# A change to a kernel

A Trainium2 kernel in raw Bass. Each change is traced through the code before it is run; then its result is given, and at the end why.

## The inputs

From the reference program:

~~~python
kernel_name = 'mk_hybrid_d1_jaxref_r8_91c56b'
~~~

The reference program's inputs, by name, type and shape:

~~~text
L0_attn_a_x: float32 [16, 256, 128]
L0_attn_a_W_attn: float32 [128, 384]
L0_attn_a_W_proj: float32 [128, 128]
L0_attn_b_W_in: float32 [128, 512]
L0_attn_b_conv_w: float32 [4, 1, 256]
L0_attn_b_conv_b: float32 [256]
L0_attn_b_W_x: float32 [256, 96]
L0_attn_b_W_dt: float32 [64, 256]
L0_attn_b_b_dt: float32 [256]
L0_attn_b_A_log: float32 [256, 16]
L0_attn_b_D: float32 [256]
L0_attn_b_W_out: float32 [256, 128]
L0_ffn_w_freq_real: float32 [128, 128]
L0_ffn_w_freq_imag: float32 [128, 128]
L0_ffn_bias: float32 [128]
~~~

## The kernel

This version passes the check below. Parts that the changes do not touch are left out, as marked.

~~~python
from contextlib import ExitStack
import numpy as np
import concourse.bass as bass
from concourse import mybir
F32 = mybir.dt.float32
BF16 = mybir.dt.bfloat16
ALU = mybir.AluOpType
ACT = mybir.ActivationFunctionType
AX = mybir.AxisListType
P = 128
B, T, C = 16, 256, 128
TT = T // P
NH, HS, NL = 16, 8, 64
NP = NH // 2
POOLED = T // NL
NITER = 6
ZC = NL + HS
VC = HS + 1
DI, DT = 256, 2
# ... lines 20 to 28 stand in the diff
LN_MOST = 2.0 ** 62
TAB = {}
_at = 0
for _name, _n in (("ident", P), ("halfsum", P), ("cos", P), ("sin", P), ("nsin", P), ("icos", P),
                  ("insin", P), ("headmask", NH), ("part1", 1), ("part2", 1), ("eps", 1), ("one", 1)):
    TAB[_name] = (_at, _at + _n)
    _at += _n
TABW = _at
def shape_tables():
    tab = np.zeros((P, TABW), np.float32)
    p = np.arange(P)
    angle = 2 * np.pi * (np.outer(p, p) % C) / C
    def put(name, a):
        tab[:, TAB[name][0]:TAB[name][1]] = a
# ... lines 43 to 58 left out
class Link:
    def __init__(self, sem, per_batch):
        self.sem, self.per_batch = sem, per_batch
    def start(self, b):
        self.base, self.n = b * self.per_batch, 0
    def __call__(self, eng, ins):
        self.n += 1
        ins.then_inc(self.sem, 1)
        eng.wait_ge(self.sem, self.base + self.n)
def hybrid_layer_kernel(nc, x, W_attn, W_proj, W_in, conv_w, conv_b, W_x, W_dt, b_dt, A_log, D, W_out,
                        w_re, w_im, bias, tab, pick, out):
    ctx = ExitStack()
    with ctx:
# ... lines 72 to 99 left out
        xin = sb("xin", [P, TT, C])
        a_xn = sb("a_xn", [P, TT, C])
# ... lines 102 to 168 left out
        PS = ctx.enter_context(nc.psum_tensor("PS", [P, 8, 512], F32))
        names = """weights_in tables_in x_in xres_in x_out
            pick_cast expA negA_ready convw_ready wx3_ready filled zeros_ready fT_ps fT_sb ffnM_ps ffnM_sb
            a_xn_ready a_xT_ps a_xT_ready v_ps v_ready qk_ps qk_ready qz_ready kz_ready lm_ready
            K_ps K_sub K_exp K_ready N_ps N_max N_exp NT_ps NT_act NT_dve nv_ps w_ready
            cs_ps Y0_ps YZ_ready L_ps L_sub L_exp LT_ps LT_act LT_dve
            heads_go sq_ps A_ready M_ready H_ready cube_ps zp_ready
            y_ps y_ready yT_ps yT_ready proj_ps x1_ready x1b_ready f_xn_ready f_xT_ps f_xT_ready f_ps x2_ready
            m_xn_ready m_xT_ps m_xT_ready conv_ps conv_out res_ps res_out gate_exp gate_cut gate_ready u_ready
            dlr_ps dlr_ready bc_ps bc_hi bc_ready dt_ps abs_read max_ready sp_ready delta_ready du_ready uD_ready sres_ready x2b_ready
            b_ps c_ps c_ready dA_ready dBu_ready h_ready hc_ready hs_ready y_acc ym_ready out_ps x3_ready x3b_ready
            g_xn_ready g_xT_ps g_xT_ready g_ps x4_ready""".split()
        S = {n: sem(n) for n in names}
        var_ready = [sem(f"var_ready{n}") for n in range(4)]
        rs0_ready = [sem(f"rs0_ready{n}") for n in range(4)]
        dve_link = [Link(sem(f"dve_link{n}"), k) for n, k in enumerate(DVE_LINKS)]
        act_link = [Link(sem(f"act_link{n}"), k) for n, k in enumerate(ACT_LINKS)]
        NW = 15
        block = ctx.enter_context(nc.Block())
        def pipeline(eng, *stages):
            def turn_of_loop(i, lowest, highest):
                for slot in range(SLOTS):
# ... lines 191 to 201 stand in the diff
        @block.sync
        def _(sp):
            def tokens(ap, b):
                return ap[bass.ds(b, 1), :, :].rearrange("b (t p) c -> p (b t) c", p=P)
            def load_x(b):
                sp.dma_start(xin[:, :, :], tokens(x, b)).then_inc(S["x_in"], 16)
            def load_residual(b):
                sp.dma_start(xres[:, :, :], tokens(x, b)).then_inc(S["xres_in"], 16)
            def store(b):
                sp.wait_ge(S["x4_ready"], b + 1)
                sp.dma_start(tokens(out, b), x4[:, :, :]).then_inc(S["x_out"], 16)
            sp.dma_start(tb[:, :], tab).then_inc(S["tables_in"], 16)
            load_x(0)
            sp.dma_start(wqkv[:, :], W_attn).then_inc(S["weights_in"], 16)
# ... lines 216 to 234 left out
            def turn_of_loop(i, with_store):
                if not isinstance(i, int) or i < B + 1:
                    if not isinstance(i, int) or i > 1:
                        sp.wait_ge(S["x1_ready"], i - 1)
                    if not isinstance(i, int) or i > 3:
                        sp.wait_ge(S["x_out"], 16 * (i - 3))
                    if not isinstance(i, int) or i > 0:
                        load_residual(i - 1)
                if not isinstance(i, int) or i < B - 1:
                    sp.wait_ge(S["a_xn_ready"], i + 1)
                    load_x(i + 1)
                if with_store:
                    store(i - 3)
            for i in range(4):
                turn_of_loop(i, i == 3)
            with sp.Fori(4, B - 1) as i:
                turn_of_loop(i, True)
            for i in range(B - 1, B + 3):
                turn_of_loop(i, True)
            sp.wait_ge(S["x_out"], 16 * B)
        @block.tensor
        def _(pe):
# ... lines 257 to 272 left out
            def turn(src, bank, done):
                for t in range(TT):
                    mm = pe.transpose(bank[:, t * P:(t + 1) * P], src[:, t, :], ident)
                mm.then_inc(done, 1)
            def project(xT, w, bank, done):
                for t in range(TT):
                    mm = pe.matmul(bank[:, t * C:(t + 1) * C], xT[:, t * P:(t + 1) * P], w,
                                   start=True, stop=True)
                mm.then_inc(done, 1)
            def by_head(bank, lhs, rhs, c0, done):
                order = [(s, 4 * s + p) for p in range(4) for s in range(2)]
                order += [(1 - s, 4 * s + p) for p in range(4) for s in range(2)]
                pe.sem_inc(S["heads_go"], 1)
                for s, q in order:
                    h = slice(s * NL, (s + 1) * NL)
                    mm = pe.matmul(pairs(bank)[h, q, c0:ZC], lhs[h, q, 0:NL], rhs[h, q, c0:ZC],
# ... lines 289 to 312 stand in the diff
                        pe.wait_ge(S["NT_act"], 2 * b + 1)
                        pe.wait_ge(S["NT_dve"], 2 * b + 1)
                    for p in range(4):
                        q = 8 * h + 2 * p
# ... lines 317 to 324 stand in the diff
                            mm = pe.transpose(PS[:, t, p * P:(p + 1) * P], EN[:, p, t * P:(t + 1) * P], ident)
                        mm.then_inc(S["NT_ps"], 1)
                if slot == 9:
                    pe.wait_ge(S["K_ready"], b + 1)
                    pe.wait_ge(S["NT_dve"], 2 * b + 2)
                    pe.matmul(PS[:, 1, :], const("halfsum"), Kw[:, :, 0:NL], start=True, stop=True
                              ).then_inc(S["cs_ps"], 1)
                    pe.wait_ge(S["NT_act"], 2 * b + 2)
                    for p in range(NP):
                        for t in range(TT):
                            mm = pe.matmul(PS[:, 0, p * 2 * VC:(p + 1) * 2 * VC], ENT[:, t, p, :],
                                           v1[:, t, 2 * p:2 * p + 2, :], start=(t == 0), stop=(t == TT - 1))
                    mm.then_inc(S["nv_ps"], 1)
# ... lines 338 to 345 stand in the diff
                    else:
                        pe.wait_ge(S["LT_act"], 2 * b + 1)
                        pe.wait_ge(S["LT_dve"], 2 * b + 1)
                    for t in range(TT):
# ... lines 350 to 357 stand in the diff
                            mm = pe.transpose(PS[:, t, p * P:(p + 1) * P],
                                              EL[:, t, 2 * p:2 * p + 2, :], ident)
                        mm.then_inc(S["LT_ps"], 1)
            def inverse(b, slot):
                j, cube = slot // 2, slot % 2
                if j < NITER and not cube:
                    pe.wait_ge(S["YZ_ready"], b * NITER + j + 1)
                    if j == 0 and (not isinstance(b, int) or b > 0):
                        pe.wait_ge(S["x2_ready"], b)
                    by_head(2, Yz, Yz, 0, S["sq_ps"])
                if j < NITER and cube:
                    pe.wait_ge(S["M_ready"], b * NITER + j + 1)
                    by_head(2, Az, Mr, NL if j == NITER - 1 else 0, S["cube_ps"])
                if slot == 12:
                    pe.wait_ge(S["zp_ready"], b + 1)
                    pe.wait_ge(S["LT_act"], 2 * b + 2)
                    pe.wait_ge(S["LT_dve"], 2 * b + 2)
                    for t in range(TT):
                        for p in range(NP):
                            at = (t * NP + p) * 2 * VC
                            mm = pe.matmul(PS[:, 2, at:at + 2 * VC], ELT[:, t, p, :], zp[:, p, :],
                                           start=True, stop=True)
                    mm.then_inc(S["y_ps"], 1)
                if slot == 13:
                    pe.wait_ge(S["y_ready"], b + 1)
                    turn(yat[:, :, :, :].rearrange("p t h d -> p t (h d)"), PS[:, 3, :], S["yT_ps"])
# ... lines 384 to 428 stand in the diff
                                       start=True, stop=True)
                    mm.then_inc(S["dt_ps"], 1)
            def sums(b, slot):
                k = NU - 1 if slot == 11 else UNIT_AT.get(slot, 0) - 1
                if k >= 0:
                    pe.wait_ge(S["hs_ready"], b * NU + k + 1)
                    pe.matmul(PS[:, 7, :], ident, hs[:, k % 2, :, :], start=(k == 0), stop=(k == NU - 1)
                              ).then_inc(S["y_acc"], 1)
            def scans(b, slot):
                if slot in UNIT_AT:
                    k = UNIT_AT[slot]
                    if k == 0:
                        pe.wait_ge(S["bc_ready"], b + 1)
                        if not isinstance(b, int) or b > 0:
# ... lines 443 to 462 left out
                if slot == 15:
                    pe.wait_ge(S["g_xn_ready"], b + 1)
                    turn(g_xn, PS[:, 6, :], S["g_xT_ps"])
# ... lines 466 to 468 left out
            pipeline(pe, (1, inverse), (3, scans), (0, softmaxes), (2, inner), (3, sums))
        @block.scalar
        def _(act):
# ... lines 472 to 474 left out
            def first_rstd(b, n):
                act.wait_ge(var_ready[n], b + 1)
                act_link[n](act, act.activation(rs[n][:, 0, :], mv[n][:, :, 1], ACT.Ln, bias=const("eps")))
                act.activation(rs[n][:, 1, :], rs[n][:, 0, :], ACT.Exp, scale=-0.5).then_inc(rs0_ready[n], 1)
            act.wait_ge(S["weights_in"], 16 * NW)
            act.wait_ge(S["tables_in"], 16)
            act.activation(negA[:, :, :], negA[:, :, :], ACT.Exp).then_inc(S["expA"], 1)
            act.wait_ge(S["expA"], 1)
            act.activation(negA[:, :, :], negA[:, :, :], ACT.Copy, scale=-1.0).then_inc(S["negA_ready"], 1)
            act.activation(pick_s[:, :, :], pick_f[:, :].rearrange("p (n m) -> p n m", m=P), ACT.Copy
                           ).then_inc(S["pick_cast"], 1)
            act.wait_ge(S["fT_ps"], 1)
            copy(fT[:, :, :], PS[:, 0, 0:2 * P].rearrange("p (a m) -> p a m", m=P)).then_inc(S["fT_sb"], 1)
            act.wait_ge(S["ffnM_ps"], 1)
# ... lines 489 to 525 stand in the diff
            def inverse(b, slot):
                j, cube = slot // 2, slot % 2
                if slot == 0:
                    act_link[1].start(b)
                if j < NITER and not cube:
                    act.wait_ge(S["sq_ps"], b * NITER + j + 1)
                    copy(Az[:, :, :], pairs(2)[:, :, 0:ZC]).then_inc(S["A_ready"], 1)
                if slot == 13:
                    act.wait_ge(S["yT_ps"], b + 1)
# ... lines 535 to 541 stand in the diff
                bank, link = PS[:, 4, :], act_link[2]
# ... lines 543 to 583 stand in the diff
                                   ).then_inc(S["sp_ready"], 1)
            def copy_c(b, slot):
                if slot == 0:
                    act_link[3].start(b)
                if slot in UNIT_AT:
                    k = UNIT_AT[slot]
                    if k >= 2:
                        act.wait_ge(S["hs_ready"], b * NU + k - 1)
                    act.wait_ge(S["c_ps"], b * NU + k + 1)
                    copy(c_sb[:, k % 2, :, :], PS[:, 6, :].rearrange("p (n t) -> p n t", t=T)
                         ).then_inc(S["c_ready"], 1)
                if slot == 0:
                    decay(b, 0)
                if slot == 13:
                    first_rstd(b, 3)
                if slot == 15:
                    act.wait_ge(S["g_xT_ps"], b + 1)
                    copy(g_xT[:, :], PS[:, 6, 0:T]).then_inc(S["g_xT_ready"], 1)
            def decay(b, k):
                if k == 0:
                    act.wait_ge(S["delta_ready"], b + 1)
                if k >= 2:
                    act.wait_ge(S["h_ready"], b * NU + k - 1)
                for d in range(DT):
                    for n in range(NQ):
                        ins = act.activation(dA[:, k % 2, d, n, 1:T], delta[:, d, 1:T], ACT.Exp,
                                             scale=negA[:, d, NQ * k + n:NQ * k + n + 1])
                ins.then_inc(S["dA_ready"], 1)
# ... lines 612 to 618 stand in the diff
            pool.memset(dA[:, :, :, :, :], 0.0)
            pool.memset(xpT[:, :], 0.0)
            pool.memset(v1[:, :, :, :], 1.0).then_inc(S["filled"], 1)
            pool.wait_ge(S["filled"], 1)
            pool.memset(zp[0:NL, :, HS], YS)
            pool.memset(zp[NL:P, :, VC + HS], YS).then_inc(S["zeros_ready"], 1)
            def biased(b, dst, src, ready, done):
                pool.wait_ge(ready, b + 1)
# ... lines 627 to 633 stand in the diff
                                       ).then_inc(S["kz_ready"], 1)
            def inverse(b, slot):
# ... lines 636 to 646 stand in the diff
                                       ).then_inc(S["delta_ready"], 1)
# ... lines 648 to 654 stand in the diff
                                       ).then_inc(S["sres_ready"], 1)
            def scans(b, slot):
                if slot in UNIT_AT:
                    k = UNIT_AT[slot]
                    pool.wait_ge(S["h_ready"], b * NU + k + 1)
                    pool.wait_ge(S["c_ready"], b * NU + k + 1)
                    pool.tensor_tensor(hc[:, :, :, :].rearrange("p d n t -> p d (n t)"),
                                       hst[:, k % 2, :, :, :].rearrange("p d n t -> p d (n t)"),
                                       c_sb[:, k % 2, :, :].rearrange("p n t -> p (n t)").unsqueeze(1)
                                       .broadcast_to([P, DT, NQ * T]), ALU.mult).then_inc(S["hc_ready"], 1)
                    pool.wait_ge(S["hc_ready"], b * NU + k + 1)
                    if k >= 2:
                        pool.wait_ge(S["y_acc"], b * NU + k - 1)
                    pool.tensor_tensor(hs[:, k % 2, :, :], hc[:, :, 0, :], hc[:, :, 1, :], ALU.add
# ... lines 669 to 674 left out
            pipeline(pool, (1, inverse), (3, scans), (2, inner), (0, softmaxes))
        @block.vector
        def _(dve):
# ... lines 678 to 687 left out
            def statistics(n, src):
                for t in range(TT):
                    ins = dve.bn_stats(st[n][:, t, :], src[:, t, :])
                dve_link[n](dve, ins)
                dve.memset(pause[:, :], 0.0)
                for t in range(TT):
                    ins = dve.bn_aggr(mv[n][:, t, :], st[n][:, t, :])
                ins.then_inc(var_ready[n], 1)
            def normalise(b, n, src, dst, done):
                link, r = dve_link[n], rs[n]
                dve.wait_ge(rs0_ready[n], b + 1)
                link(dve, dve.tensor_tensor(r[:, 2, :], r[:, 1, :], r[:, 1, :], ALU.mult))
                link(dve, dve.scalar_tensor_tensor(out=r[:, 3, :], in0=mv[n][:, :, 1], scalar=EPS,
                                                   in1=r[:, 2, :], op0=ALU.add, op1=ALU.mult))
                link(dve, dve.tensor_scalar(r[:, 2, :], r[:, 3, :], -0.5, 1.5, ALU.mult, ALU.add))
                link(dve, dve.tensor_tensor(r[:, 3, :], r[:, 2, :], r[:, 1, :], ALU.mult))
                for t in range(TT):
                    ins = dve.tensor_scalar(dst[:, t, :], src[:, t, :], mv[n][:, t, 0:1], r[:, 3, t:t + 1],
                                            ALU.subtract, ALU.mult)
                ins.then_inc(done, 1)
            def spread(ap, n):
                return ap.unsqueeze(2).broadcast_to([ap.shape[0], ap.shape[1], n])
# ... lines 710 to 729 stand in the diff
                                      AX.X, ALU.add).then_inc(S["lm_ready"], 1)
                    dve.wait_ge(S["lm_ready"], b + 1)
# ... lines 732 to 757 stand in the diff
                if slot == 9:
                    dve.wait_ge(S["cs_ps"], b + 1)
                    link(dve, dve.tensor_reduce(den[:, :], PS[:, 1, :].rearrange("p (q m) -> p q m", m=NL),
                                                AX.X, ALU.max))
                    dve.reciprocal(rden[:, :], den[:, :])
                    dve.wait_ge(S["nv_ps"], b + 1)
                    nv = PS[:, 0, 0:NP * 2 * VC].rearrange("p (q c) -> p q c", c=2 * VC)
                    for s in range(2):
                        h = slice(s * NL, (s + 1) * NL)
                        ins = dve.reciprocal(rsumN[h, :], nv[h, :, s * VC + HS])
                    link(dve, ins)
                    for s in range(2):
                        h = slice(s * NL, (s + 1) * NL)
                        ins = dve.tensor_tensor(Kw[h, :, NL:ZC], nv[h, :, s * VC:s * VC + HS],
                                                spread(rsumN[h, :], HS), ALU.mult)
                    ins.then_inc(S["w_ready"], 1)
                if slot == 10:
                    dve.wait_ge(S["Y0_ps"], b + 1)
                    if not isinstance(b, int) or b > 0:
# ... lines 777 to 791 stand in the diff
            def inverse(b, slot):
                j, cube, last = slot // 2, slot % 2, slot // 2 == NITER - 1
                c0 = NL if last else 0
                if slot == 0:
                    dve_link[1].start(b)
                    dve.wait_ge(S["YZ_ready"], b * NITER + 1)
                if j < NITER and not cube:
                    dve.wait_ge(S["A_ready"], b * NITER + j + 1)
                    if j > 0:
                        dve.wait_ge(S["YZ_ready"], b * NITER + j + 1)
                    for dst, part, ready in ((Mr, -1.0 / 7.0, "M_ready"), (Hz, -15.0 / 13.0, "H_ready")):
                        dve.scalar_tensor_tensor(out=dst[:, :, c0:ZC], in0=Az[:, :, c0:ZC], scalar=part / YS,
                                                 in1=Yz[:, :, c0:ZC], op0=ALU.mult, op1=ALU.add
                                                 ).then_inc(S[ready], 1)
# ... lines 806 to 817 left out
                                                 in1=pairs(2)[:, :, 0:ZC], op0=ALU.mult, op1=ALU.add
                                                 ).then_inc(S["YZ_ready"], 1)
                if slot == 12:
                    dve.wait_ge(S["y_ps"], b + 1)
                    yp = PS[:, 2, 0:TT * NH * VC].rearrange("p (t c) -> p t c", c=VC)
                    dve_link[1](dve, dve.reciprocal(rsumL[:, :], yp[:, :, HS]))
                    dve.tensor_tensor(yat[:, :, :, :].rearrange("p t h d -> p (t h) d"), yp[:, :, 0:HS],
                                      spread(rsumL[:, :], HS), ALU.mult).then_inc(S["y_ready"], 1)
                if slot == 14:
                    dve.wait_ge(S["proj_ps"], b + 1)
                    dve.wait_ge(S["xres_in"], 16 * b + 16)
                    add_rows(x1, xres, PS[:, 2, :], S["x1_ready"])
                    dve.wait_ge(S["x1_ready"], b + 1)
# ... lines 831 to 837 stand in the diff
            def inner(b, slot):
                bank, link = PS[:, 4, :], dve_link[2]
                if slot == 0:
                    link.start(b)
                    dve.wait_ge(S["x2_ready"], b + 1)
# ... lines 843 to 875 stand in the diff
                    dve.wait_ge(S["x2b_ready"], b + 1)
            def scans(b, slot):
                link = dve_link[3]
                if slot == 0:
                    link.start(b)
                    dve.wait_ge(S["du_ready"], b + 1)
                if slot in UNIT_AT:
                    k = UNIT_AT[slot]
                    dve.wait_ge(S["b_ps"], b * NU + k + 1)
                    if k >= 2:
                        dve.wait_ge(S["h_ready"], b * NU + k - 1)
                    dve.tensor_tensor(dBu[:, k % 2, :, :, :],
                                      PS[:, 5, :].rearrange("p (n t) -> p n t", t=T).unsqueeze(1)
# ... lines 889 to 899 left out
                if slot == 12:
# ... lines 901 to 903 left out
                    link(dve, dve.tensor_tensor(ysum[:, :, :], uD[:, :, :],
                                                PS[:, 7, :].rearrange("p (d t) -> p d t", t=T), ALU.add))
                    dve.tensor_tensor(ym[:, :, :], ysum[:, :, :], sres[:, :, :], ALU.mult
                                      ).then_inc(S["ym_ready"], 1)
                if slot == 13:
                    dve.wait_ge(S["out_ps"], b + 1)
                    add_rows(x3, x2b, PS[:, 5, :], S["x3_ready"])
                    dve.wait_ge(S["x3_ready"], b + 1)
                    statistics(3, x3)
                if slot == 14:
                    normalise(b, 3, x3, g_xn, S["g_xn_ready"])
                if slot == 16:
                    dve.wait_ge(S["g_ps"], b + 1)
                    dve.wait_ge(S["x3b_ready"], b + 1)
# ... lines 918 to 924 stand in the diff
        'L0_attn_b_D', 'L0_attn_b_W_out', 'L0_ffn_w_freq_real', 'L0_ffn_w_freq_imag', 'L0_ffn_bias']
def kernel(**inputs):
    import numpy as _np
    import concourse.bacc as _bacc
    from concourse import mybir as _mybir
    from concourse.bass_utils import run_bass_kernel_spmd as _run
    nc = _bacc.Bacc("TRN2", target_bir_lowering=False, num_devices=1)
    tab, pick = shape_tables()
    arrays, args = {}, []
    for name, a in [(n, inputs[n]) for n in _INS] + [("tab", tab), ("pick", pick)]:
        a = _np.ascontiguousarray(a)
        arrays[f"in_{name}"] = a
        args.append(nc.dram_tensor(f"in_{name}", a.shape, _mybir.dt.from_np(a.dtype), kind="ExternalInput").ap())
    args.append(nc.dram_tensor("out_x", (B, T, C), F32, kind="ExternalOutput").ap())
# ... lines 939 to 941 left out
~~~

## The check

Each version is built for the chip and then run in the instruction-level simulator with its race detector on. The run must end, and the outputs must be finite and agree with the reference within bounds. A version can fail by a data race, a semaphore race, a deadlock, NaN or inf, wrong values, a read of memory that it has not written, or a refusal by the build. The simulator fills memory that was never written with NaN and refuses most reads of bytes that still belong to an earlier tile.

## Change 1, to the kernel above

~~~diff
--- before.py
+++ after.py
@@ -20,9 +20,9 @@
 NS, RK, KC = 16, 64, 4
 NQ = 2
 NU = NS // NQ
-SLOTS = 17
+SLOTS = 18
 UNIT_AT = {0: 0, 1: 1, 3: 2, 4: 3, 6: 4, 7: 5, 9: 6, 10: 7}
-DVE_LINKS = (12, 6, 7, 6)
+DVE_LINKS = (5, 6, 7, 6, 7)
 ACT_LINKS = (1, 1, 3, 1)
 EPS = 1e-5
 YS = 1.75 ** 0.5
@@ -191,11 +191,11 @@
                     for n, stage in stages:
                         if lowest <= n <= highest:
                             stage(i - n, slot)
-            for i in range(3):
-                turn_of_loop(i, 0, i)
-            with eng.Fori(3, B) as i:
-                turn_of_loop(i, 0, 3)
-            for i in range(B, B + 3):
+            for i in range(-1, 3):
+                turn_of_loop(i, -1, i)
+            with eng.Fori(3, B - 1) as i:
+                turn_of_loop(i, -1, 3)
+            for i in range(B - 1, B + 3):
                 turn_of_loop(i, i - B + 1, 3)
         def pairs(bank):
             return PS[:, bank:bank + 2, :].rearrange("p e (q m) -> p (e q) m", m=P)
@@ -289,24 +289,27 @@
                                    start=True, stop=True)
                 mm.then_inc(done, 1)
             def softmaxes(b, slot):
+                if slot == 0:
+                    pe.wait_ge(S["a_xn_ready"], b + 1)
+                    if not isinstance(b, int) or b > 0:
+                        pe.wait_ge(S["LT_act"], 2 * b)
+                        pe.wait_ge(S["LT_dve"], 2 * b)
+                    turn(a_xn, PS[:, 0, :], S["a_xT_ps"])
                 if slot == 1:
-                    pe.wait_ge(S["a_xn_ready"], b + 1)
-                    turn(a_xn, PS[:, 0, :], S["a_xT_ps"])
-                if slot == 2:
                     pe.wait_ge(S["a_xT_ready"], b + 1)
                     project(a_xT, wqkv[:, 2 * C:3 * C], PS[:, 1, :], S["v_ps"])
                     for n in range(2):
                         mm = pe.matmul(PS[:, 0, n * T:(n + 1) * T], wqkv[:, n * C:(n + 1) * C], a_xT[:, :],
                                        start=True, stop=True)
                     mm.then_inc(S["qk_ps"], 1)
-                if slot == 4:
+                if slot == 3:
                     pe.wait_ge(S["qz_ready"], b + 1)
                     for p in range(NP):
                         mm = pe.matmul(PS[:, 0, p * NL:(p + 1) * NL], qz[:, 2 * p:2 * p + 2, :], klu[:, :],
                                        start=True, stop=True)
                     mm.then_inc(S["K_ps"], 1)
-                if slot in (5, 7):
-                    h = (slot - 5) // 2
+                if slot in (4, 6):
+                    h = (slot - 4) // 2
                     if h == 0:
                         pe.wait_ge(S["K_sub"], b + 1)
                     else:
@@ -317,8 +320,8 @@
                         mm = pe.matmul(PS[:, p // 2, p % 2 * T:(p % 2 + 1) * T], qz[:, q:q + 2, :],
                                        qkT[:, 1, :], start=True, stop=True)
                     mm.then_inc(S["N_ps"], 1)
-                if slot in (6, 8):
-                    h = (slot - 6) // 2
+                if slot in (5, 7):
+                    h = (slot - 5) // 2
                     pe.wait_ge(S["N_exp"], 2 * b + h + 1)
                     for t in range(TT):
                         for p in range(4):
@@ -338,8 +341,8 @@
                 if slot == 10:
                     pe.wait_ge(S["w_ready"], b + 1)
                     by_head(0, Kw, Kw, 0, S["Y0_ps"])
-                if slot in (11, 13):
-                    h = (slot - 11) // 2
+                if slot in (12, 14):
+                    h = (slot - 12) // 2
                     if h == 0:
                         pe.wait_ge(S["YZ_ready"], b * NITER + 1)
                         pe.wait_ge(S["kz_ready"], b + 1)
@@ -350,8 +353,8 @@
                         mm = pe.matmul(PS[:, t, :], qkT[:, 0, t * P:(t + 1) * P], kz[:, 8 * h:8 * h + 8, :],
                                        start=True, stop=True)
                     mm.then_inc(S["L_ps"], 1)
-                if slot in (12, 14):
-                    h = (slot - 12) // 2
+                if slot in (13, 15):
+                    h = (slot - 13) // 2
                     pe.wait_ge(S["L_exp"], 2 * b + h + 1)
                     for t in range(TT):
                         for p in range(4):
@@ -384,45 +387,45 @@
                 if slot == 14:
                     pe.wait_ge(S["yT_ready"], b + 1)
                     project(yT, wproj[:, :], PS[:, 2, :], S["proj_ps"])
-                if slot == 15:
+                if slot == 16:
                     pe.wait_ge(S["f_xn_ready"], b + 1)
                     turn(f_xn, PS[:, 3, :], S["f_xT_ps"])
-                if slot == 16:
+                if slot == 17:
                     pe.wait_ge(S["f_xT_ready"], b + 1)
                     project(f_xT, ffnM[:, :], PS[:, 2, :], S["f_ps"])
             def inner(b, slot):
                 bank = PS[:, 4, :]
-                if slot == 1:
+                if slot == 2:
                     pe.wait_ge(S["m_xn_ready"], b + 1)
                     turn(m_xn, bank, S["m_xT_ps"])
-                if slot == 2:
+                if slot == 3:
                     pe.wait_ge(S["m_xT_ready"], b + 1)
                     for d in range(DT):
                         for k in range(KC):
                             mm = pe.matmul(bank[:, d * T:(d + 1) * T], wconv[:, k, d * P:(d + 1) * P],
                                            xpT[:, k:k + T], start=(k == 0), stop=(k == KC - 1))
                     mm.then_inc(S["conv_ps"], 1)
-                if slot == 3:
+                if slot == 4:
                     pe.wait_ge(S["conv_out"], b + 1)
                     for d in range(DT):
                         mm = pe.matmul(bank[:, d * T:(d + 1) * T], win[:, DI + d * P:DI + (d + 1) * P],
                                        xpT[:, KC - 1:KC - 1 + T], start=True, stop=True)
                     mm.then_inc(S["res_ps"], 1)
-                if slot == 7:
+                if slot == 8:
                     pe.wait_ge(S["res_out"], b + 1)
                     pe.wait_ge(S["u_ready"], b + 1)
                     for d in range(DT):
                         mm = pe.matmul(bank[0:RK, 0:T], wx[:, d, 0:RK], u[:, d, :],
                                        start=(d == 0), stop=(d == DT - 1))
                     mm.then_inc(S["dlr_ps"], 1)
-                if slot == 8:
+                if slot == 10:
                     pe.wait_ge(S["dlr_ready"], b + 1)
                     for s in range(2):
                         for d in range(DT):
                             mm = pe.matmul(bank[0:3 * NS, s * T:(s + 1) * T], wx3[:, d, s, :, :], u[:, d, :],
                                            start=(d == 0), stop=(d == DT - 1))
                     mm.then_inc(S["bc_ps"], 1)
-                if slot == 9:
+                if slot == 12:
                     pe.wait_ge(S["bc_hi"], b + 1)
                     for d in range(DT):
                         mm = pe.matmul(bank[:, d * T:(d + 1) * T], wdt[:, d * P:(d + 1) * P], dlr[:, :],
@@ -489,37 +492,38 @@
             copy(ffnM[:, :], PS[:, 1, 0:P]).then_inc(S["ffnM_sb"], 1)
             act.wait_ge(S["negA_ready"], 1)
             act.wait_ge(S["zeros_ready"], 1)
+            def prepare(b, slot):
+                if slot == 15:
+                    act_link[0].start(b)
+                    first_rstd(b, 0)
             def softmaxes(b, slot):
                 if slot == 0:
-                    act_link[0].start(b)
-                    first_rstd(b, 0)
-                if slot == 1:
                     act.wait_ge(S["a_xT_ps"], b + 1)
                     copy(a_xT[:, :], PS[:, 0, 0:T]).then_inc(S["a_xT_ready"], 1)
-                if slot == 2:
+                if slot == 1:
                     act.wait_ge(S["qk_ps"], b + 1)
                     copy(qkT[:, :, :], PS[:, 0, :].rearrange("p (a t) -> p a t", a=2)).then_inc(S["qk_ready"], 1)
-                if slot == 4:
+                if slot == 3:
                     act.wait_ge(S["K_sub"], b + 1)
                     act.activation(Kw[:, :, 0:NL], Kw[:, :, 0:NL], ACT.Exp).then_inc(S["K_exp"], 1)
-                if slot in (5, 7):
-                    h = (slot - 5) // 2
+                if slot in (4, 6):
+                    h = (slot - 4) // 2
                     act.wait_ge(S["N_max"], 2 * b + h + 1)
                     for p in range(4):
                         ins = act.activation(EN[:, p, :], PS[:, p // 2, p % 2 * T:(p % 2 + 1) * T], ACT.Exp,
                                              bias=nmaxN[:, 4 * h + p:4 * h + p + 1])
                     ins.then_inc(S["N_exp"], 1)
-                if slot in (6, 8):
-                    h = (slot - 6) // 2
+                if slot in (5, 7):
+                    h = (slot - 5) // 2
                     act.wait_ge(S["NT_ps"], 4 * b + 2 * h + 1)
                     copy(ENT[:, 0, 4 * h:4 * h + 4, :], PS[:, 0, :].rearrange("p (q m) -> p q m", m=P)
                          ).then_inc(S["NT_act"], 1)
-                if slot in (11, 13):
-                    h = (slot - 11) // 2
+                if slot in (12, 14):
+                    h = (slot - 12) // 2
                     act.wait_ge(S["L_sub"], 2 * b + h + 1)
                     act.activation(EL[:, :, :, :], EL[:, :, :, :], ACT.Exp).then_inc(S["L_exp"], 1)
-                if slot in (12, 14):
-                    h = (slot - 12) // 2
+                if slot in (13, 15):
+                    h = (slot - 13) // 2
                     act.wait_ge(S["LT_ps"], 4 * b + 2 * h + 1)
                     copy(ELT[:, 0, 4 * h:4 * h + 4, :], PS[:, 0, :].rearrange("p (q m) -> p q m", m=P)
                          ).then_inc(S["LT_act"], 1)
@@ -535,7 +539,7 @@
                     copy(yT[:, :], PS[:, 3, 0:T]).then_inc(S["yT_ready"], 1)
                 if slot == 14:
                     first_rstd(b, 1)
-                if slot == 15:
+                if slot == 16:
                     act.wait_ge(S["f_xT_ps"], b + 1)
                     copy(f_xT[:, :], PS[:, 3, 0:T]).then_inc(S["f_xT_ready"], 1)
             def inner(b, slot):
@@ -543,41 +547,41 @@
                 if slot == 0:
                     link.start(b)
                     first_rstd(b, 2)
-                if slot == 1:
+                if slot == 2:
                     act.wait_ge(S["m_xT_ps"], b + 1)
                     copy(xpT[:, KC - 1:KC - 1 + T], bank[:, 0:T]).then_inc(S["m_xT_ready"], 1)
-                if slot == 2:
+                if slot == 3:
                     act.wait_ge(S["conv_ps"], b + 1)
                     for d in range(DT):
                         ins = act.activation(vr[:, 0, d, :], bank[:, d * T:(d + 1) * T], ACT.Identity,
                                              bias=convb[:, d:d + 1])
                     ins.then_inc(S["conv_out"], 1)
-                if slot == 3:
+                if slot == 4:
                     act.wait_ge(S["res_ps"], b + 1)
                     copy(vr[:, 1, :, :], bank.rearrange("p (d t) -> p d t", t=T)).then_inc(S["res_out"], 1)
                     act.wait_ge(S["res_out"], b + 1)
                     act.activation(gate[:, :, :, :], vr[:, :, :, :], ACT.Exp, scale=-1.0
                                    ).then_inc(S["gate_exp"], 1)
-                if slot == 5:
+                if slot == 6:
                     act.wait_ge(S["gate_cut"], b + 1)
                     link(act, act.activation(gate[:, :, :, :], gate[:, :, :, :], ACT.Ln, bias=const("one")))
                     act.activation(gate[:, :, :, :], gate[:, :, :, :], ACT.Exp, scale=-1.0
                                    ).then_inc(S["gate_ready"], 1)
-                if slot == 7:
+                if slot == 8:
                     act.wait_ge(S["dlr_ps"], b + 1)
                     copy(dlr[:, :], bank[0:RK, 0:T]).then_inc(S["dlr_ready"], 1)
-                if slot == 8:
+                if slot == 10:
                     act.wait_ge(S["bc_ps"], b + 1)
                     src = bank[0:3 * NS, :].rearrange("p (s t) -> p s t", t=T)
                     copy(bc[:, :, :], src)
                     copy(bch[:, :, :], src).then_inc(S["bc_hi"], 1)
-                if slot == 9:
+                if slot == 12:
                     act.wait_ge(S["dt_ps"], b + 1)
                     for d in range(DT):
                         ins = act.activation(spa[:, d, :], bank[:, d * T:(d + 1) * T], ACT.Abs,
                                              bias=bdt[:, d:d + 1])
                     ins.then_inc(S["abs_read"], 1)
-                if slot == 10:
+                if slot == 13:
                     act.wait_ge(S["abs_read"], b + 1)
                     link(act, act.activation(spa[:, :, :], spa[:, :, :], ACT.Exp, scale=-1.0))
                     act.activation(spa[:, :, :], spa[:, :, :], ACT.Ln, bias=const("one")
@@ -612,7 +616,7 @@
             def decays(b, slot):
                 if slot in UNIT_AT and UNIT_AT[slot] < NU - 1:
                     decay(b, UNIT_AT[slot] + 1)
-            pipeline(act, (1, inverse), (3, copy_c), (0, softmaxes), (2, inner), (3, decays))
+            pipeline(act, (1, inverse), (3, copy_c), (-1, prepare), (0, softmaxes), (2, inner), (3, decays))
         @block.gpsimd
         def _(pool):
             pool.memset(zp[:, :, :], 0.0)
@@ -627,7 +631,7 @@
                 pool.tensor_tensor(dst[:, :, :], src[:, :, :], bias_b[:, :].unsqueeze(1).broadcast_to([P, TT, C]),
                                    ALU.add).then_inc(done, 1)
             def softmaxes(b, slot):
-                if slot == 4:
+                if slot == 3:
                     pool.wait_ge(S["lm_ready"], b + 1)
                     pool.tensor_tensor(kz[:, :, :], lm[:, 1, :].unsqueeze(1).broadcast_to([P, NH, NL]),
                                        const("headmask").unsqueeze(2).broadcast_to([P, NH, NL]), ALU.mult
@@ -636,11 +640,11 @@
                 if slot == 14:
                     biased(b, x1b, x1, S["x1_ready"], S["x1b_ready"])
             def inner(b, slot):
-                if slot == 6:
+                if slot == 7:
                     pool.wait_ge(S["gate_ready"], b + 1)
                     pool.tensor_tensor(u[:, :, :], vr[:, 0, :, :], gate[:, 0, :, :], ALU.mult
                                        ).then_inc(S["u_ready"], 1)
-                if slot == 12:
+                if slot == 14:
                     pool.wait_ge(S["sp_ready"], b + 1)
                     pool.wait_ge(S["max_ready"], b + 1)
                     pool.tensor_tensor(delta[:, :, :], spp[:, :, :], spa[:, :, :], ALU.add
@@ -648,7 +652,7 @@
                     pool.wait_ge(S["delta_ready"], b + 1)
                     pool.tensor_tensor(du[:, :, :], delta[:, :, :], u[:, :, :], ALU.mult
                                        ).then_inc(S["du_ready"], 1)
-                if slot == 13:
+                if slot == 15:
                     if not isinstance(b, int) or b > 0:
                         pool.wait_ge(S["ym_ready"], b)
                     pool.tensor_tensor(sres[:, :, :], vr[:, 1, :, :], gate[:, 1, :, :], ALU.mult
@@ -710,20 +714,25 @@
             def add_rows(dst, src, bank, done):
                 dve.tensor_tensor(dst[:, :, :], src[:, :, :], bank[:, 0:T].rearrange("p (t c) -> p t c", c=C),
                                   ALU.add).then_inc(done, 1)
+            def prepare(b, slot):
+                if slot == 15:
+                    dve_link[0].start(b)
+                    dve.wait_ge(S["x_in"], 16 * b + 16)
+                    statistics(0, xin)
+                if slot == 16:
+                    if not isinstance(b, int) or b > 0:
+                        dve.wait_ge(S["a_xT_ps"], b)
+                    normalise(b, 0, xin, a_xn, S["a_xn_ready"])
             def softmaxes(b, slot):
-                link = dve_link[0]
+                link = dve_link[4]
                 if slot == 0:
                     link.start(b)
-                    dve.wait_ge(S["x_in"], 16 * b + 16)
-                    statistics(0, xin)
                 if slot == 1:
-                    normalise(b, 0, xin, a_xn, S["a_xn_ready"])
-                if slot == 2:
                     dve.wait_ge(S["v_ps"], b + 1)
                     dve.tensor_copy(v1[:, :, :, 0:HS].rearrange("p t h d -> p (t h) d"),
                                     PS[:, 1, 0:T].rearrange("p (t d) -> p t d", d=HS)
                                     ).then_inc(S["v_ready"], 1)
-                if slot == 3:
+                if slot == 2:
                     dve.wait_ge(S["qk_ready"], b + 1)
                     dve.tensor_reduce(lm[:, :, :].rearrange("p a l -> p (a l)"),
                                       qkT[:, :, :].rearrange("p a (l r) -> p (a l) r", r=POOLED),
@@ -732,26 +741,26 @@
                     dve.tensor_scalar(klu[:, :], lm[:, 1, :], 1.0 / POOLED, None, ALU.mult)
                     dve.tensor_tensor(qz[:, :, :], lm[:, 0, :].unsqueeze(1).broadcast_to([P, NH, NL]),
                                       spread(const("headmask"), NL), ALU.mult).then_inc(S["qz_ready"], 1)
-                if slot == 4:
+                if slot == 3:
                     dve.wait_ge(S["K_ps"], b + 1)
                     sc = PS[:, 0, :].rearrange("p (q m) -> p q m", m=NL)
                     link(dve, dve.tensor_reduce(nmaxK[:, :], sc, AX.X, ALU.max, negate=True))
                     dve.tensor_tensor(Kw[:, :, 0:NL], sc, spread(nmaxK[:, :], NL), ALU.add
                                       ).then_inc(S["K_sub"], 1)
-                if slot in (5, 7):
-                    h = (slot - 5) // 2
+                if slot in (4, 6):
+                    h = (slot - 4) // 2
                     dve.wait_ge(S["N_ps"], 2 * b + h + 1)
                     dve.tensor_reduce(nmaxN[:, 4 * h:4 * h + 4],
                                       PS[:, 0:2, :].rearrange("p g (j t) -> p (g j) t", t=T),
                                       AX.X, ALU.max, negate=True).then_inc(S["N_max"], 1)
-                if slot == 5:
+                if slot == 4:
                     dve.wait_ge(S["K_exp"], b + 1)
                     link(dve, dve.tensor_reduce(sumK[:, :], Kw[:, :, 0:NL], AX.X, ALU.add))
                     link(dve, dve.reciprocal(rsumK[:, :], sumK[:, :]))
                     dve.tensor_tensor(Kw[:, :, 0:NL], Kw[:, :, 0:NL], spread(rsumK[:, :], NL), ALU.mult
                                       ).then_inc(S["K_ready"], 1)
-                if slot in (6, 8):
-                    h = (slot - 6) // 2
+                if slot in (5, 7):
+                    h = (slot - 5) // 2
                     dve.wait_ge(S["NT_ps"], 4 * b + 2 * h + 2)
                     dve.tensor_copy(ENT[:, 1, 4 * h:4 * h + 4, :], PS[:, 1, :].rearrange("p (q m) -> p q m", m=P)
                                     ).then_inc(S["NT_dve"], 1)
@@ -777,15 +786,15 @@
                         dve.wait_ge(S["H_ready"], b * NITER)
                     dve.tensor_tensor(Yz[:, :, :], pairs(0)[:, :, 0:ZC], spread(rden[:, :], ZC), ALU.mult
                                       ).then_inc(S["YZ_ready"], 1)
-                if slot in (11, 13):
-                    h = (slot - 11) // 2
+                if slot in (12, 14):
+                    h = (slot - 12) // 2
                     dve.wait_ge(S["L_ps"], 2 * b + h + 1)
                     flat = PS[:, 0:2, :].rearrange("p a (j m) -> p (a j) m", m=NL)
                     link(dve, dve.tensor_reduce(nmaxL[:, :], flat, AX.X, ALU.max, negate=True))
                     dve.tensor_tensor(EL[:, :, :, :].rearrange("p t j m -> p (t j) m"), flat,
                                       spread(nmaxL[:, :], NL), ALU.add).then_inc(S["L_sub"], 1)
-                if slot in (12, 14):
-                    h = (slot - 12) // 2
+                if slot in (13, 15):
+                    h = (slot - 13) // 2
                     dve.wait_ge(S["LT_ps"], 4 * b + 2 * h + 2)
                     dve.tensor_copy(ELT[:, 1, 4 * h:4 * h + 4, :], PS[:, 1, :].rearrange("p (q m) -> p q m", m=P)
                                     ).then_inc(S["LT_dve"], 1)
@@ -831,7 +840,7 @@
                     statistics(1, x1)
                 if slot == 15:
                     normalise(b, 1, x1, f_xn, S["f_xn_ready"])
-                if slot == 16:
+                if slot == 17:
                     dve.wait_ge(S["f_ps"], b + 1)
                     dve.wait_ge(S["x1b_ready"], b + 1)
                     add_rows(x2, x1b, PS[:, 2, :], S["x2_ready"])
@@ -843,33 +852,33 @@
                     statistics(2, x2)
                 if slot == 1:
                     normalise(b, 2, x2, m_xn, S["m_xn_ready"])
-                if slot == 4:
+                if slot == 5:
                     dve.wait_ge(S["gate_exp"], b + 1)
                     dve.tensor_scalar(gate[:, :, :, :], gate[:, :, :, :], LN_MOST, None, ALU.min
                                       ).then_inc(S["gate_cut"], 1)
-                if slot == 9:
+                if slot == 11:
                     dve.wait_ge(S["bc_hi"], b + 1)
                     link(dve, dve.scalar_tensor_tensor(out=bc[:, :, :], in0=bch[:, :, :],
                                                        scalar=const("part1")[0:3 * NS, :], in1=bc[:, :, :],
                                                        op0=ALU.mult, op1=ALU.add))
                     link(dve, dve.tensor_copy(bch[:, :, :], bc[:, :, :]))
-                if slot == 10:
+                if slot == 13:
                     dve.wait_ge(S["abs_read"], b + 1)
                     for d in range(DT):
                         ins = dve.tensor_scalar(spp[:, d, :], bank[:, d * T:(d + 1) * T], bdt[:, d:d + 1], 0.0,
                                                 ALU.add, ALU.max)
                     ins.then_inc(S["max_ready"], 1)
-                if slot == 12:
+                if slot == 14:
                     dve.scalar_tensor_tensor(out=bcs[:, :, :], in0=bch[:, :, :],
                                              scalar=const("part2")[0:3 * NS, :], in1=bc[:, :, :],
                                              op0=ALU.mult, op1=ALU.add).then_inc(S["bc_ready"], 1)
-                if slot == 13:
+                if slot == 15:
                     if not isinstance(b, int) or b > 0:
                         dve.wait_ge(S["ym_ready"], b)
                     for d in range(DT):
                         ins = dve.tensor_scalar(uD[:, d, :], u[:, d, :], dskip[:, d:d + 1], None, ALU.mult)
                     ins.then_inc(S["uD_ready"], 1)
-                if slot == 14:
+                if slot == 15:
                     if not isinstance(b, int) or b > 0:
                         dve.wait_ge(S["x3_ready"], b)
                     dve.tensor_copy(x2b[:, :, :], x2[:, :, :]).then_inc(S["x2b_ready"], 1)
@@ -918,7 +927,7 @@
                     if isinstance(b, int) and b > 0:
                         dve.wait_ge(S["x_out"], 16 * b)
                     add_rows(x4, x3b, PS[:, 5, :], S["x4_ready"])
-            pipeline(dve, (1, inverse), (0, softmaxes), (2, inner), (3, scans))
+            pipeline(dve, (1, inverse), (3, scans), (-1, prepare), (0, softmaxes), (2, inner))
             assert [l.n for l in dve_link] == list(DVE_LINKS)
 _INS = ['L0_attn_a_x', 'L0_attn_a_W_attn', 'L0_attn_a_W_proj', 'L0_attn_b_W_in', 'L0_attn_b_conv_w',
         'L0_attn_b_conv_b', 'L0_attn_b_W_x', 'L0_attn_b_W_dt', 'L0_attn_b_b_dt', 'L0_attn_b_A_log',
~~~

### Trace

1. Hunks in order.
 - Constants: `SLOTS` 17 to 18. `DVE_LINKS` (12, 6, 7, 6) to (5, 6, 7, 6, 7), which adds one Link and one semaphore.
 - `pipeline`: turns start at -1, `Fori(3, B - 1)`, tail from B-1, and stage offset -1 is allowed.
 - PE `softmaxes`: the a_xn transpose moves to slot 0 with new `LT_act`/`LT_dve` waits (bank 0). v/qk go to 1, K to 3, N to 4/6, NT to 5/7, L to 12/14, LT to 13/15 (banks 0, 1).
 - PE `inverse`: f_xT to 16, f to 17 (banks 3, 2). PE `inner` (bank 4): 2, 3, 4, 8, 10, 12.
 - ACT: `prepare` at slot 15 (rs[0], act_link[0]). Softmax, inverse and inner slots move alike.
 - Pool: kz to 3, u to 7, delta/du to 14, sres to 15.
 - DVE: `prepare` at 15/16 (xin, st/mv/rs[0], a_xn). Softmaxes use `dve_link[4]`. Inner moves to 5, 11, 13, 14, 15, 15. Scans move ahead of prepare, softmaxes and inner.

2. Turn bounds, B = 16. At i=-1 only n=-1 qualifies, giving `prepare(0)`. At i=0: prepare(1), softmaxes(0). The loop runs i=3..14 with n=-1..3; i=14 prepares 15. At i=15 `lowest` is 0, so no prepare(16). At i=18 only n=3 runs, batch 15. Each stage sees batches 0..15 once.

3. Link counts. prepare: one link in `statistics`, four in `normalise`, 5. Softmaxes: nmaxK 1, sumK and rsumK 2, slot 9 2, slots 12/14 2, total 7. Inner: 1+4+2 = 7. Inverse: 1+4+1 = 6. Scans: 1+4+1 = 6. These match the tuple and the final assert. Each link has one incrementing engine and its own base, so no foreign increment can satisfy a wait. The named semaphores number 109; var_ready, rs0_ready and the links add 17, giving 126, under the Trainium skill's 256.

4. Does x_in deadlock? In turn i DVE slot 15 waits `16 * b + 16` with b=i+1. SP issues `load_x(i + 1)` in turn i after `a_xn_ready` ≥ i+1, met by DVE in turn i-1 slot 16. The earlier SP waits are `x1_ready` ≥ i-1 (turn i-1 slot 14) and `x_out` ≥ 16(i-3), the store of batch i-4 whose x4 was made in turn i-1 slot 16. For i=0 the load follows turn -1's a_xn. At i=14 SP loads 15. No cycle there, and the same `a_xn_ready` wait protects xin from overwriting.

5. a_xn overwrite: prepare(i+1) normalises after `dve.wait_ge(S["a_xT_ps"], b)`, value i+1, so batch i's transposes are complete. For b=0 nothing earlier reads it. st[0], mv[0], rs[0]: the next statistics follow the previous normalise on DVE's FIFO with many waited instructions between. ACT writes rs[0] only after `var_ready[0]`, which comes from an instruction behind that normalise.

6. Bank 0 at PE slot 0. Previous readers are the ACT copies of LT at slot 15; `LT_act` ≥ 2b covers both halves. Bank 1's DVE reads are covered by `LT_dve` ≥ 2b. For b=0 the setup copies of fT and ffnM out of banks 0 and 1 precede `first_rstd(0, 0)` on ACT, and a_xn_ready(1) depends on its result. Slot 1 writes qk to bank 0 after `a_xT_ready`. Slot 3 writes K after qz_ready, which follows qk_ready. N in slot 4 needs K_sub, a DVE instruction behind the v1 copy from bank 1. Y0 still needs w_ready, and L still needs YZ_ready.

7. ELT: inverse(i-1) reads it in slot 12; softmaxes(i) first overwrites it in slot 13. `LT_ps` comes from PE after the y matmuls, and PE completes matmuls in order. kz, qkT, v1 and EL are rewritten only after PE results that follow the previous batch's L and LT work. Yz: DVE still runs inverse slot 10 before the softmaxes write, and the `H_ready` wait stays.

8. Inverse tail: x1 in 14, f_xn in 15, f_xT PE/ACT in 16, f in 17 with `x2_ready`. PE's next slot 0 waits `x2_ready` ≥ b before touching banks 2 and 3. x2 of batch i-1 is written at DVE slot 17; inner(i-2) copies x2 to x2b at slot 15, earlier on the same queue, and DVE waits for that copy's `x2b_ready` right behind it. Closed.

9. Inner chain. m_xT 2, conv 3, res 4, gate cut 5, gate 6, u 7, dlr 8, bc 10, part1 11, dt 12, max/softplus 13, delta/du/bcs 14, uD/sres/x2b 15. Every wait points to an earlier slot, or to an earlier step of the same one. dt overwrites bank 4 after `bc_hi`, incremented by the second ACT copy. The next batch's m_xT follows m_xn_ready, behind the DVE max read, which itself waited abs_read.

10. Does the sres move to slot 15 let ACT overwrite vr[:,1] or gate too early? ACT inner writes vr[:,1] and gate in slot 4 of the next turn. copy_c runs earlier in ACT's order; in slot 3 (k=2) it waits `hs_ready` ≥ b*NU+1. Pool produces that value after sres in its queue. hs and sres use the same partitions, so each Q7 core does sres before its share of hs, and completion needs all cores. Ordered. u: Pool's rewrite at 7 needs gate_ready, behind gate_cut on DVE, behind uD; PE's bc reads precede conv_ps. bc/bch: ACT's slot 10 rewrite depends on u_ready through the same gate_cut, behind bcs.

11. bcs at slot 14 rewrites what PE scans(b-1) read in slots up to 10. DVE slot 13 waited `abs_read`, hence dt_ps, a PE matmul behind those reads. du and delta: Pool waited h_ready for unit 7 at slot 10, and `sp_ready` follows ACT's last decay at slot 9. uD and sres keep their `ym_ready` waits, met by DVE slot 12 of the same turn.

12. Can the new DVE order cycle? Slot 0: scans need b_ps (PE before softmaxes) and, if the hidden scan waits for it, dA of unit 0, made in ACT's copy_c before prepare, softmaxes and inner. Later dA units come from ACT's decays in the preceding unit slot: unit 3 at slot 4 needs ACT to finish slot 3, whose K_exp needs DVE's slot 3 softmaxes, already earlier. Unit 5 at slot 7 needs ACT slot 6, whose N_exp needs DVE slot 6. Slot 13: ACT's first_rstd(b, 3) needs the DVE scans part, now first; PE's out_ps lines are hidden, but the printed g steps at 15 and 16 keep their places. Slot 15: ACT prepare needs DVE statistics, which need only normalise 1 (ACT 14) and x_in. PE LT needs L_exp from ACT 14. Slot 16: DVE scans need g_ps, ahead of prepare's rs0_ready from ACT 15. No backward edge found. Lines 443–462 and 889–899 are left out and unchanged.

13. x4 in the loop has no explicit `x_out` wait. At turn i SP waits `x_out` ≥ 16(i-3) before load_residual(i-1), and DVE waits that `xres_in` in slot 14 before x4 in slot 16. At i=15, b=12 is an int and waits 192, met by store(11) from SP turn 14. Closed; arithmetic is untouched, so values stay the same.

14. Forecast: no fault found. The riskiest access is the early a_xn rewrite with the bank 0 transpose at slot 0, closed by `dve.wait_ge(S["a_xT_ps"], b)` and `pe.wait_ge(S["LT_act"], 2 * b)`. The remaining doubt is in the scan lines left out.

Verdict before the run: it passes the check (chance of passing: 88 in 100).

### Result

The version passed the check.

## Why change 1 passed

A near version failed with a data race:

~~~text
PsumBankConflict: PSUM bank conflict (core 0): PE WRITE(PS) and the earlier Activation READ(PS) both use PSUM bank 0, partitions 0-31, and nothing orders them: the earlier instruction is Activation instruction #26 and engine PE is only synchronized with Activation instructions through #25.
Prior Instruction I-2561 : ACT Activation wait:S[LT_ps]>=3 out=[dt.float32@ELT_set+512:[[2048, 128], [1, 512]]] in=[dt.float32@PS_set:[[4096, 128], [1, 512]], 0, 1, 0] func=ActivationFunctionType.Copy  update:S[LT_act]++1
[cut]
~~~

From that version to this one:

~~~diff
--- before.py
+++ after.py
@@ -292,4 +292,7 @@
                 if slot == 0:
                     pe.wait_ge(S["a_xn_ready"], b + 1)
+                    if not isinstance(b, int) or b > 0:
+                        pe.wait_ge(S["LT_act"], 2 * b)
+                        pe.wait_ge(S["LT_dve"], 2 * b)
                     turn(a_xn, PS[:, 0, :], S["a_xT_ps"])
                 if slot == 1:
~~~

The easiest place to break is PSUM bank 0 at PE slot 0. `turn(a_xn, PS[:, 0, :], S["a_xT_ps"])` writes the bank that ACT reads at slot 15 of the previous batch when it copies into `ELT[:, 0, ...]`.

Before the change, `a_xn_ready` also ordered that pair. Normalising a batch needed `first_rstd(b, 0)`, which ACT issued at slot 0, behind the previous batch's LT copies. Now `prepare` runs it at slot 15, and ACT's pipeline lists `prepare` before `softmaxes`. The statistics for the next batch can therefore be ready while the last copy is still outstanding, and `a_xn_ready` no longer covers it.

`pe.wait_ge(S["LT_act"], 2 * b)` restores the order, since each batch adds two increments.

The near version lacks this wait and its `LT_dve` partner. Its message names an ACT read with `wait:S[LT_ps]>=3` and `update:S[LT_act]++1`. From `4 * b + 2 * h + 1`, that is b = 0, h = 1. The PE write is likely batch 1's slot 0 transpose.

The deciding rule comes from the message and the Trainium skill's PSUM page: two engines on one bank and quadrant need an order. The `LT_dve` wait looks redundant on DVE's in-order queue, because normalise at slot 16 follows the copy at slot 15; removing it alone is not run.

The trace in hindsight. The forecast was right. Step 6 decided it: "`LT_act` ≥ 2b covers both halves" is the line whose absence broke the near version. The recount gives 109 named semaphores and 126 in all, link totals 5, 6, 7, 6, 7, and 192 for the `x_out` wait. Step 6 did not say why the wait had become necessary, namely that `first_rstd` moved ahead of the slot 15 copy. Step 12 rested in part on the scan lines left out, and step 3's inverse count spans left-out lines. The pass settles those doubts for the simulator; nothing was run on a chip.

To carry over. When a producer stage is moved earlier in a software pipeline, check which PSUM bank reuse its ready semaphore used to order indirectly, and whether a direct wait on the last reader now covers it.
